# A change to a kernel

A Trainium2 kernel in raw Bass. Each change is traced through the code before it is run; then its result is given, and at the end why.

## The inputs

From the reference program:

~~~python
kernel_name = 'mk_recurrent_d1_jaxref_r8_f52d35'
~~~

The reference program's inputs, by name, type and shape:

~~~text
L0_attn_hidden_states: float32 [2, 1024, 512]
L0_attn_in_proj_w: float32 [512, 2048]
L0_attn_conv_w: float32 [1024, 4]
L0_attn_conv_b: float32 [1024]
L0_attn_x_proj_w: float32 [64, 1024]
L0_attn_dt_proj_w: float32 [1024, 32]
L0_attn_dt_bias: float32 [1024]
L0_attn_A_log: float32 [1024, 16]
L0_attn_D_param: float32 [1024]
L0_attn_out_proj_w: float32 [512, 1024]
L0_attn_dt_ln_w: float32 [32]
L0_attn_B_ln_w: float32 [16]
L0_attn_C_ln_w: float32 [16]
L0_ffn_gate_q: int32 [1376, 512]
L0_ffn_gate_scale: float32 [1376]
L0_ffn_gate_A: float32 [512, 32]
L0_ffn_gate_B: float32 [32, 1376]
L0_ffn_up_q: int32 [1376, 512]
L0_ffn_up_scale: float32 [1376]
L0_ffn_up_A: float32 [512, 32]
L0_ffn_up_B: float32 [32, 1376]
L0_ffn_down_q: int32 [512, 1376]
L0_ffn_down_scale: float32 [512]
L0_ffn_down_A: float32 [1376, 32]
L0_ffn_down_B: float32 [32, 512]
~~~

## The kernel

This version passes the check below. Parts that the changes do not touch are left out, as marked.

~~~python
from contextlib import ExitStack
import numpy as np
import concourse.bass as bass
from concourse import mybir
F32 = mybir.dt.float32
I32 = mybir.dt.int32
ALU = mybir.AluOpType
ACT = mybir.ActivationFunctionType
AX = mybir.AxisListType
P = 128
NB, L, H = 2, 1024, 512
D, NS, R, KC = 1024, 16, 32, 4
E = R + 2 * NS
I = 1376
IT = 11
IM = 126
HK, DB, TB = H // P, D // P, L // P
HALVES, DH = 2, DB // 2
CH = L // HALVES
JD = CH // P
LN_EPS, RMS_EPS = 1e-5, 1e-6
Q_ZERO, Q_STEP, LR_SCALE = 7.5, 0.005, 0.02
CW, CB, DTB, DP, AL = 0, KC, KC + 1, KC + 2, KC + 3
NCC = AL + NS
W_HALF = IT + DH
W_USES = DB + HALVES * W_HALF
FILL = 3
LATE = IT - FILL
STEPS = [("z", i, s) for i in range(DH) for s in range(2 * HK)] + [("d", j, s) for j in range(CH // P)
                                                                  for s in range(IT)]
QUARTERS = 4 * (NS - LATE)
def steps_of(p):
    return STEPS[len(STEPS) * p // QUARTERS:len(STEPS) * (p + 1) // QUARTERS]
def ends(p):
    done = []
    for kind, i, s in steps_of(p):
        if kind == "z" and s % HK == HK - 1:
            done.append(("z", i, s // HK))
# ... lines 39 to 48 stand in the diff
YG = 3
YD = TB - YA
Y_ORDER = [2, 0, 3, 4, 5, 1, 6, 7]
Y_POS = [Y_ORDER.index(tb) for tb in range(TB)]
TD_HALF = (NS - 1) * YD + TB
TC_HALF = (NS - 1) * YA
SCRATCH = 2048
LR_USES = 3 * IT
QD = 3
def prepared(m):
    return range(IT * m // (DB - 1), IT * (m + 1) // (DB - 1)) if m + 1 < DB else range(0)
A_USES = DB
M_HALF = 2 * IT + 2 * DH + JD
TH_HALF = DH + JD // 2
M_USES = HALVES * M_HALF + TB
def build(nc, x, w_in, chan, w_x, w_dt, ln_w, w_out, gu_q, gu_s, dn_q, dn_s, lr_a, lr_b, out):
    ctx = ExitStack()
    with ctx:
        def sb(name, shape, dt=F32):
            return ctx.enter_context(nc.sbuf_tensor(name, shape, dt))
        def sem(name):
            return ctx.enter_context(nc.semaphore(name))
        w_gu = nc.dram_tensor("w_gu_scratch", [IT, P, 2 * HK * IM], F32).ap()
        ss_rows = nc.dram_tensor("ss_rows_scratch", [NB, E, L], F32).ap()
        z_rows = nc.dram_tensor("z_scratch", [NB, DB, P, L], F32).ap()
        g_rows = nc.dram_tensor("g_scratch", [NB, L, H], F32).ap()
        xnT = sb("xnT", [P, HK, L])
        xc = sb("xc", [P, DB, L])
        dt = sb("dt", [P, DH, L])
        dtx = sb("dtx", [P, DH, L])
        yT = sb("yT", [P, TB, DH * P])
        hb = sb("hb", [P, 2 * DH, L])
        ub = sb("ub", [P, 2, L])
        bn = sb("bn", [P, 2, L])
        yc = sb("yc", [P, 3, YG, DH * P])
        hid = sb("hid", [P, IT, CH])
        w_dn = sb("w_dn", [P, IT, H])
        w_ts = sb("w_ts", [P, 2, 2 * HK * IM])
        th = sb("th", [P, 2, CH])
        ident = sb("ident", [P, P])
        cc = sb("cc", [P, DB, NCC])
        lnw = sb("lnw", [P, E])
        st = sb("st", [P, TB, 6])
        mv = sb("mv", [P, TB, 2])
        rs = sb("rs", [P, TB])
        nm = sb("nm", [P, TB])
        ssm = sb("ssm", [P, TB, E])
# ... lines 96 to 103 stand in the diff
        xt = hid[:, 0:TB, :]
        gt = dtx[:, :, :].rearrange("p i (s c) -> p (i s) c", c=H)
        hid_flat = hid[:, :, :].rearrange("p a c -> p (a c)")
        dt_flat = dt[:, :, :].rearrange("p a c -> p (a c)")
        dtx_flat = dtx[:, :, :].rearrange("p a c -> p (a c)")
        WT = 2 * HK * IM
        wf = hid_flat[:, 0:QD * WT].rearrange("p (t c) -> p t c", t=QD)
        qs = [a[:, t, 0:WT].bitcast(I32) for a in (ub, bn) for t in range(2)]
        la = hid_flat[0:3 * R, QD * WT:QD * WT + IT * IM]
        lb = dtx_flat[0:3 * R, 0:IT * IM]
        scales = dt_flat[:, 0:2 * IT * IM + H]
        w_is = w_ts[:, :, 0:HK * P].rearrange("p t (k j) -> p t k j", k=HK)
# ... lines 116 to 123 stand in the diff
        s_past = sem("s_past")
        s_const = sem("s_const")
        s_fc = sem("s_fc")
        s_ident = sem("s_ident")
        s_negA = sem("s_negA")
        s_prep = sem("s_prep")
        s_q = [sem(f"s_q{t}") for t in range(QD)]
        s_scl = sem("s_scl")
        s_lr = sem("s_lr")
        s_deq = sem("s_deq")
# ... lines 134 to 142 left out
        s_tact = sem("s_T_act")
# ... lines 144 to 155 left out
        s_wx = sem("s_wx")
        s_wdt = sem("s_wdt")
        s_xp = sem("s_xp")
        s_xr = sem("s_xr")
        s_xt = sem("s_xt")
        s_xpr = sem("s_xpr")
        s_sq = sem("s_sq")
        s_ms = sem("s_ms")
        s_rms = sem("s_rms")
        s_rinv = sem("s_rinv")
# ... lines 166 to 171 stand in the diff
        s_e = sem("s_e")
        s_e1 = sem("s_e1")
        s_ln = sem("s_ln")
        s_nd = sem("s_nd")
        s_rl = sem("s_rl")
        s_dt = sem("s_dt")
        s_dtx = sem("s_dtx")
        s_B = [sem("s_B0"), sem("s_B1")]
        s_u = sem("s_u")
        s_a = sem("s_a")
# ... lines 182 to 196 left out
        CREDITS = {
            "vector": [(s_af, 2), (s_mf, 2), (s_deq, QD), (s_lrr, 3), (s_xc, 2), (s_scan, 2),
                       (s_y, 1), (s_ybr, 1)],
            "scalar": [(s_tact, 2)] + [(s, 16) for s in s_wst],
# ... lines 201 to 206 left out
        def t_group(b, h, n, tb):
            return b * T_DVE + h * (NS * TB) + n * TB + tb
        def summed(b, h, n, tb):
            at = n * YD + tb if n < NS - 1 else (NS - 1) * YD + Y_POS[tb]
            return (b * HALVES + h) * TD_HALF + at
        def by_dve(n, tb):
            return n == NS - 1 or tb < YD
        def ring(n, e):
            return (2 * n + e) % 3
        def copied(b, h, n, tb):
            return (b * HALVES + h) * TC_HALF + n * YA + tb - YD
        def gathered(b, h, n):
            return 16 * ((b * HALVES + h) * (NS - 2) + n)
# ... lines 220 to 223 left out
        def landed(b, off):
            return b * (8 * W_USES) + 16 * (off // 2 + 1)
        def w_half(h, n):
            return DB + h * W_HALF + n
        def m_half(b, h, j):
            return b * M_USES + h * M_HALF + j
        def unit(b, h, n, i):
            return b * (HALVES * NS * DH) + h * NS * DH + n * DH + i
        def fg_use(b, h, n):
            return b * (HALVES * W_HALF) + h * W_HALF + n
        def m_late(b, h, kind, i, c):
            return m_half(b, h, 2 * IT + (2 * i + c if kind == "z" else 2 * DH + i))
        def th_done(b, h, kind, i, c):
            return (b * HALVES + h) * (IT + 2 * DH + JD) + IT + (2 * i + c if kind == "z" else 2 * DH + i) + 1
        def th_stored(b, h, n):
            return 16 * ((b * HALVES + h) * TH_HALF + n + 2)
        def soft_tmp(i):
            return dtx[:, i, :], [ub[:, 0, :], ub[:, 1, :], hb[:, DH, :], hb[:, DH + 3, :]][i]
        def log_tile(i):
            return psA[:, i, :] if i < 2 else soft_tmp(i)[1]
        def blk(b, h, i):
            return b * DB + h * DH + i
        def lr_bank(part):
            return psM[:, 1, :] if part == 0 else psT[:, part - 1, :]
        def b_loads(b, h, pair):
            return b * (16 * HALVES * NS // 2) + (16 * (h * NS // 2 + 1)) + pair * 16
        def give_credits(engine, name):
            for s, n in CREDITS[name]:
                engine.sem_inc(s, n)
        def after_wait(engine):
            engine.sem_inc(s_past, 1)
        block = ctx.enter_context(nc.Block())
        @block.sync
        def _(sp):
            give_credits(sp, "sync")
            def load_x(b):
# ... lines 260 to 266 stand in the diff
            def load_q(turn):
                t = turn % QD
                sp.wait_ge(s_deq, turn + 1)
                if turn % 2 == 0:
                    sp.dma_start(qs[t], gu_q[turn // 2]).then_inc(s_q[t], 16)
                else:
                    sp.dma_start(qs[t][0:IM, 0:H], dn_q[turn // 2]).then_inc(s_q[t], 16)
            load_x(0)
            sp.dma_start(cc[:, :, :], chan).then_inc(s_const, 16)
            sp.dma_start(lnw[:, :], ln_w.to_broadcast([P, E])).then_inc(s_const, 16)
            load_w_in(0, 0)
            sp.dma_start(scales[:, 0:2 * IT * IM], gu_s.to_broadcast([P, 2 * IT * IM])).then_inc(s_fc, 16)
            sp.dma_start(scales[:, 2 * IT * IM:], dn_s.to_broadcast([P, H])).then_inc(s_fc, 16)
# ... lines 280 to 286 left out
            for b in range(NB):
                for m in range(DB):
                    if m + 2 < DB:
                        load_w_in(b, m + 2)
                    if b == 0:
                        for j in prepared(m):
                            for turn in range(2 * j + QD, min(2 * j + QD + 2, 2 * IT)):
                                load_q(turn)
                def load_g(n, off, t):
                    sp.wait_ge(s_wp, w_use(b, off) + 1)
                    sp.dma_start(w_ts[:, t, :], w_gu[n]).then_inc(s_w[t], 16)
                if b == 0:
                    for t in range(QD):
# ... lines 300 to 308 stand in the diff
                        sp.wait_ge(s_u, unit(b, h, n, 0) + 4)
                        sp.dma_start(bn[:, t, :], ss_rows[b, bass.ds(n + R, 1), :].to_broadcast([P, L])).then_inc(s_B[t], 16)
                    def load_z(i):
                        off = w_half(h, IT + i)
                        sp.wait_ge(s_wp, w_use(b, off) + 1)
                        sp.dma_start(w_is[:, off % 2, :, :], w_in[DB + h * DH + i]).then_inc(s_w[off % 2], 16)
                    def store(kind, i, c):
                        t = c if kind == "z" else i % 2
                        sp.wait_ge(s_mf, m_late(b, h, kind, i, c) + 3)
                        if kind == "z":
                            place = z_rows[b, h * DH + i, :, c * CH:(c + 1) * CH]
# ... lines 320 to 331 stand in the diff
                        elif what[0] == "Z":
                            load_z(what[1])
                        elif what[0] == "G":
                            if h + 1 < HALVES:
                                load_g(what[1], w_half(h + 1, what[1]), w_half(h + 1, what[1]) % 2)
                        elif what[0] == "back":
                            sp.wait_ge(s_tfd, t_group(b, h, NS - 1, 0))
                            for t in range(2):
                                sp.wait_ge(s_ths[t], th_stored(b, h, DH - 1))
                            for i in range(DH):
                                sp.dma_start(hb[:, i, :], z_rows[b, h * DH + i]).then_inc(s_zl, 16)
# ... lines 343 to 350 stand in the diff
                                sp.dma_start(w_o, w_out).then_inc(s_wo, 16)
                        else:
                            store(*what)
                sp.wait_ge(s_u, unit(b, HALVES, 0, 0) + 8)
                for t in range(2):
                    sp.wait_ge(s_ths[t], th_stored(b, HALVES - 1, TH_HALF - 1))
                sp.dma_start(gt, g_rows[b].rearrange("(a p) h -> p a h", p=P)).then_inc(s_gl, 16)
                sp.wait_ge(s_fd, b * TB + TB)
                sp.dma_start(xt, x[b].rearrange("(a p) h -> p a h", p=P)).then_inc(s_xg, 16)
                if b + 1 < NB:
                    sp.wait_ge(s_tfd, t_group(b, HALVES, 0, 0))
                    load_small()
                    sp.wait_ge(s_yb, blk(b, HALVES, 0))
# ... lines 364 to 371 left out
        def _(pool):
            give_credits(pool, "gpsimd")
            pool.memset(ident[:, :], 0.0).then_inc(s_ident, 1)
            pool.wait_ge(s_ident, 1)
            pool.affine_select(out=ident[:, :], in_=ident[:, :], compare_op=ALU.not_equal, fill=1.0,
                               base=0, pattern=[[-1, P]], channel_multiplier=1).then_inc(s_ident, 1)
            def layer_norm(b):
                pool.wait_ge(s_nm, b + 1)
                after_wait(pool)
                for tb in range(TB):
                    pool.tensor_scalar(yT[:, tb, :], yT[:, tb, :], rs[:, tb:tb + 1], nm[:, tb:tb + 1],
                                       ALU.mult, ALU.add).then_inc(s_xn, 1)
            layer_norm(0)
            for b in range(NB):
                for h in range(HALVES):
                    def input(n, t, i):
                        pool.wait_ge(s_scan, unit(b, h, n, i) + 1)
                        pool.tensor_tensor(ub[:, i % 2, :], dtx[:, i, :], bn[:, t, :], ALU.mult).then_inc(s_u, 1)
                    pool.wait_ge(s_B[0], b_loads(b, h, 0))
                    for i in range(DH):
                        pool.wait_ge(s_dtx, blk(b, h, i) + 1)
                        input(0, 0, i)
                    def gather_y(n, e):
                        pool.wait_ge(s_tcp, copied(b, h, n, YD + e * YG + YG))
                        pool.wait_ge(s_yacc[e], gathered(b, h, n - 1))
                        pool.dma_start(yT[:, YD + e * YG:YD + e * YG + YG, :].rearrange("p a c -> p (a c)"),
                                       yc[:, ring(n, e), :, :].rearrange("p a c -> p (a c)"),
                                       accum_op=ALU.add).then_inc(s_yacc[e], 16)
                    for n in range(1, NS):
# ... lines 401 to 407 left out
                    gather_y(NS - 2, 1)
                pool.wait_ge(s_xg, 16 * b + 16)
                after_wait(pool)
                def add_x(tb):
                    pool.wait_ge(s_mf, m_half(b, HALVES, 0) + tb + 3)
                    pool.tensor_tensor(xt[:, tb, :], xt[:, tb, :], gt[:, tb, :], ALU.add).then_inc(s_o, 1)
# ... lines 414 to 418 left out
        def _(act):
            give_credits(act, "scalar")
            def layer_norm(b):
                act.wait_ge(s_mv, b * TB + TB)
                act.activation(rs[:, :], mv[:, :, 1], ACT.Sqrt, bias=LN_EPS).then_inc(s_std, 1)
                for tb in range(TB):
                    act.wait_ge(s_tfa, t_use(b, tb) + 1)
                    act.activation(xnT[:, :, tb * P:(tb + 1) * P],
                                   psT[:, tb % 2, :].rearrange("p (k t) -> p k t", k=HK),
                                   ACT.Copy).then_inc(s_tact, 1)
            act.wait_ge(s_const, 32)
            act.activation(negA, negA, ACT.Exp).then_inc(s_negA, 1)
            layer_norm(0)
            for b in range(NB):
                def start_conv(m):
                    act.wait_ge(s_wp, w_use(b, m) + 3)
                    act.wait_ge(s_xc, b * DB + m + 1)
                    act.activation(tmp[:, m % 2, :], psA[:, m % 2, :], ACT.Identity,
                                   bias=hc[:, m, KC:KC + 1], scale=hc[:, m, KC - 1:KC]).then_inc(s_acc, 1)
                act.wait_ge(s_prep, 1)
                act.wait_ge(s_y, b * DB + 1)
                start_conv(0)
                for m in range(DB):
                    act.wait_ge(s_af, a_use(b, m) + 3)
                    act.activation(xc[:, m, :], tmp[:, m % 2, :], ACT.Silu).then_inc(s_xc, 1)
                    if m + 1 < DB:
                        start_conv(m + 1)
                    if b == 0:
# ... lines 447 to 464 stand in the diff
                        e, w = soft_tmp(i)
                        v = psA[:, i % 2, :]
                        bias = cc[:, h * DH + i, DTB:DTB + 1]
                        act.wait_ge(s_dtp, k + 1)
# ... lines 469 to 475 stand in the diff
                        act.wait_ge(s_abs, k + 1)
                        act.activation(e, e, ACT.Exp, scale=-1.0).then_inc(s_e, 1)
                        act.wait_ge(s_e, k + 1)
                        if h and i == 2:
                            act.wait_ge(s_tfd, t_group(b, h, 0, 0))
                        act.activation(w, e, ACT.Identity, bias=1.0).then_inc(s_e1, 1)
                    def log(h, i):
                        k = blk(b, h, i)
                        act.wait_ge(s_e1, k + 1)
                        act.wait_ge(s_nd, k + 1)
                        act.activation(log_tile(i), soft_tmp(i)[1], ACT.Ln).then_inc(s_ln, 1)
                    def decay(n, i):
                        act.wait_ge(s_scan, unit(b, h, n, i) + 1)
                        act.activation(psA[:, i % 2, :], dt[:, i, :], ACT.Exp,
                                       scale=negA[:, h * DH + i, bass.ds(n, 1)]).then_inc(s_a, 1)
                    def tanh_gate(n, t):
                        act.wait_ge(s_fg, fg_use(b, h, n) + 1)
                        act.activation(th[0:IM, t, :], psM[0:IM, 0, :], ACT.Tanh, scale=0.5).then_inc(s_th, 1)
                    def scale_y(n, tb):
                        act.wait_ge(s_tfd, t_group(b, h, n, Y_POS[tb]) + 1)
                        if n == 0:
                            if h:
                                act.wait_ge(s_yb, blk(b, h, 0))
# ... lines 499 to 504 left out
                        act.activation(to, psT[:, Y_POS[tb] % 2, :], ACT.Copy,
                                       scale=ssm[:, tb, R + NS + n:R + NS + n + 1]).then_inc(s_tcp, 1)
                    def ahead(n):
                        tanh_gate(n, n % 2)
                    def tanh_late(kind, i, c):
                        t = c if kind == "z" else i % 2
                        if kind == "d":
                            act.wait_ge(s_fd, b * TB + h * JD + i + 1)
                        elif c == 0:
                            act.wait_ge(s_fg, fg_use(b, h, IT + i) + 1)
                        else:
                            act.wait_ge(s_wp, w_use(b, w_half(h, IT + i)) + 3)
                        if kind == "z" and i == 0:
                            n = IT - 1 - (IT - 1 - c) % 2
                            act.wait_ge(s_mf, m_half(b, h, 2 * n + 1) + 3)
                        else:
                            act.wait_ge(s_ths[t], th_stored(b, h, (i if kind == "z" else DH + i // 2) - 1))
                        act.activation(th[:, t, :], psM[:, t, :], ACT.Tanh, scale=0.5).then_inc(s_th, 1)
                    for t in range(2):
                        act.wait_ge(s_ths[t], th_stored(b, h, -1))
                    if h == 0:
                        ahead(0)
                        for i in range(DH):
# ... lines 528 to 534 stand in the diff
                        log(h, i)
                    if h:
                        ahead(0)
                    for i in range(DH):
                        act.wait_ge(s_dt, blk(b, h, i) + 1)
                        decay(0, i)
                        if i == 1:
                            ahead(2 - h)
                    if h:
                        ahead(2)
# ... lines 545 to 553 left out
                    for p in range(QUARTERS):
# ... lines 555 to 562 left out
                        if h + 1 < HALVES and LATE + p // 4 == NS - 1:
                            if p % 4 > 1:
                                one_plus_exp(h + 1, p % 4 - 2)
                            relu_abs(h + 1, p % 4)
# ... lines 567 to 571 left out
        def _(pe):
            give_credits(pe, "tensor")
            def layer_norm(b, tb):
                pe.wait_ge(s_xn, b * TB + tb + 1)
                pe.wait_ge(s_tact, t_use(b, tb) + 1)
                for k in range(HK):
                    mm = pe.transpose(psT[:, tb % 2, k * P:(k + 1) * P], yT[:, tb, k * P:(k + 1) * P], ident[:, :])
                mm.then_inc(s_tfa, 1)
            def in_proj(t, dst):
                for c in range(2):
                    for k in range(HK):
                        mm = pe.matmul(psA[:, dst, c * 512:(c + 1) * 512], w_is[:, t, k, :],
                                       xnT[:, k, c * 512:(c + 1) * 512], start=(k == 0), stop=(k == HK - 1))
                return mm
            def low_rank(j):
                pe.wait_ge(s_lrr, 3 * j + 3)
                at = slice(j * IM, (j + 1) * IM)
                for k in range(HK):
                    for gu in range(2):
                        rows = slice(gu * R, (gu + 1) * R)
                        mm = pe.matmul(lr_bank(gu)[:, k * IM:(k + 1) * IM], la[rows, k * P:(k + 1) * P],
                                       lb[rows, at], start=True, stop=True)
                        if k == HK - 1:
                            mm.then_inc(s_lr, 1)
                rows = slice(2 * R, 3 * R)
                pe.matmul(lr_bank(2)[0:IM, :], la[rows, at], lb[rows, 0:H], start=True, stop=True).then_inc(s_lr, 1)
            def gate_up(b, h, n, t, q, land):
                gu = q // 2
                if q == 0:
                    pe.wait_ge(s_w[t], land)
                if q % 2 == 0:
                    pe.wait_ge(s_mf, m_half(b, h, 2 * n + gu) + 1)
                for k in range(2 * (q % 2), 2 * (q % 2) + 2):
                    at = (gu * HK + k) * IM
                    mm = pe.matmul(psM[0:IM, gu, :], w_ts[:, t, at:at + IM],
                                   xnT[:, k, h * CH:(h + 1) * CH], start=(k == 0), stop=(k == HK - 1))
                if q % 2 == 1:
                    mm.then_inc(s_fg if gu == 0 else s_wp, 1)
# ... lines 610 to 612 left out
            for b in range(NB):
                pe.wait_ge(s_tact, t_use(b, TB) + 2)
                def x_part(m):
                    pe.wait_ge(s_w[m % 2], landed(b, m))
                    pe.wait_ge(s_af, a_use(b, m) + 1)
                    in_proj(m % 2, m % 2).then_inc(s_wp, 1)
                def x_proj(k):
                    pe.wait_ge(s_xc, b * DB + k + 3)
                    for c in range(2):
                        mm = pe.matmul(psM[c * E:(c + 1) * E, 0, :], wx[:, k, :], xc[:, k, c * CH:(c + 1) * CH],
                                       start=(k == 0), stop=(k == DB - 1))
                    return mm
# ... lines 625 to 636 left out
                            if j + 1 < IT:
                                low_rank(j + 1)
                    if m > 0:
                        x_proj(m - 1)
                x_proj(DB - 1).then_inc(s_xp, 1)
                if b == 0:
                    pe.wait_ge(s_lrr, LR_USES + 3)
                pe.wait_ge(s_xr, b + 1)
                for a in range(JD):
                    mm = pe.transpose(psT[:, 0, a * P:(a + 1) * P], xr[:, a * P:(a + 1) * P], ident[:, :])
# ... lines 647 to 675 stand in the diff
                        pe.wait_ge(s_ybr, blk(b, h - 1, i) + 1)
                        for tb in range(TB):
                            mm = pe.transpose(psT[:, tb // 4, tb % 4 * P:(tb % 4 + 1) * P],
                                              yT[:, tb, i * P:(i + 1) * P], ident[:, :])
                        mm.then_inc(s_yb, 1)
                    def turn(n, t, tb):
                        at = Y_POS[tb]
                        if at == 0:
                            pe.wait_ge(s_scan, unit(b, h, n, DH) + 2)
                            if h:
                                pe.wait_ge(s_ybr, blk(b, h, 0) + 1)
# ... lines 687 to 692 left out
                        for i in range(DH):
                            mm = pe.transpose(psT[:, at % 2, i * P:(i + 1) * P],
                                              hb[:, t * DH + i, tb * P:(tb + 1) * P], ident[:, :])
                        mm.then_inc(s_tfd, 1)
                    def z_part(i, step):
                        off = w_half(h, IT + i)
                        c, k = divmod(step, HK)
                        if step == 0:
                            pe.wait_ge(s_w[off % 2], landed(b, off))
                        if k == 0:
                            pe.wait_ge(s_mf, m_late(b, h, "z", i, c) + 1)
                        mm = pe.matmul(psM[:, c, :], w_is[:, off % 2, k, :], xnT[:, k, c * 512:(c + 1) * 512],
                                       start=(k == 0), stop=(k == HK - 1))
                        if k == HK - 1:
                            mm.then_inc(s_fg if c == 0 else s_wp, 1)
                    def down(j, k):
# ... lines 709 to 711 left out
                            pe.wait_ge(s_mf, m_half(b, h, 2 * IT - 1) + 3)
                        mm = pe.matmul(psM[:, j % 2, :], hid[0:IM, k, j * P:(j + 1) * P], w_dn[0:IM, k, :],
                                       start=(k == 0), stop=(k == IT - 1))
                        if k == IT - 1:
                            mm.then_inc(s_fd, 1)
                    if h == HALVES:
                        break
                    def ahead(n):
                        for q in range(4):
                            gate_up(b, h, n, w_half(h, n) % 2, q, landed(b, w_half(h, n)))
# ... lines 722 to 730 stand in the diff
                            gate_up(b, h, 0, w_half(h, 0) % 2, i, landed(b, w_half(h, 0)))
                    for n in range(1, FILL):
                        ahead(n)
                    for n in range(LATE):
                        for q in range(4):
                            turn(n, n % 2, Y_ORDER[2 * q])
                            turn(n, n % 2, Y_ORDER[2 * q + 1])
                            gate_up(b, h, n + FILL, w_half(h, n + FILL) % 2, q, landed(b, w_half(h, n + FILL)))
                    for p in range(QUARTERS):
                        n, q = LATE + p // 4, p % 4
                        if h + 1 < HALVES and n == NS - 1:
# ... lines 742 to 749 left out
                def out_part(tb, ks):
                    if ks[0] == 0:
                        pe.wait_ge(s_mf, m_half(b, HALVES, 0) + tb + 1)
                    for k in ks:
                        if tb == 0:
                            pe.wait_ge(s_y, b * DB + k + 2)
                        mm = pe.matmul(psM[:, tb % 2, :], xc[:, k, tb * P:(tb + 1) * P], w_o[:, k, :],
                                       start=(k == 0), stop=(k == DB - 1))
                    if ks[-1] == DB - 1:
                        mm.then_inc(s_sp, 1)
# ... lines 760 to 765 left out
                if b + 1 < NB:
                    pe.wait_ge(s_ybr, blk(b, HALVES, 0) + 1)
# ... lines 768 to 773 left out
        def _(dve):
# ... lines 775 to 777 left out
            psT_row = psT[:, :, :].rearrange("p a c -> p (a c)")
            def statistics(b):
# ... lines 780 to 782 left out
                for tb in range(TB):
                    dve.wait_ge(s_st, b * TB + tb + 1)
                    dve.bn_aggr(mv[:, tb, :], st[:, tb, :]).then_inc(s_mv, 1)
            def scale_shift(b):
                dve.wait_ge(s_std, b + 1)
                dve.reciprocal(rs[:, :], rs[:, :]).then_inc(s_rstd, 1)
                dve.wait_ge(s_rstd, b + 1)
                stt(nm[:, :], mv[:, :, 0], -1.0, rs[:, :], ALU.mult, ALU.mult).then_inc(s_nm, 1)
            def dequantise(j):
# ... lines 792 to 794 left out
                for gu in range(2):
                    sl = slice(gu * HK * IM, (gu + 1) * HK * IM)
                    at = (2 * j + gu) * IM
                    scale = scales[:, at:at + IM].rearrange("p (k i) -> p k i", k=1).to_broadcast([P, HK, IM])
                    ins = stt(wf[:, t, sl].rearrange("p (k i) -> p k i", k=HK),
                              qs[turn % QD][:, sl].rearrange("p (k i) -> p k i", k=HK), -Q_ZERO, scale, ALU.add, ALU.mult)
                ins.then_inc(s_deq, 1)
                turn += 1
                dve.wait_ge(s_q[turn % QD], 16 * (turn // QD) + 16)
                stt(w_dn[0:IM, j, :], qs[turn % QD][0:IM, 0:H], -Q_ZERO, scales[0:IM, 2 * IT * IM:], ALU.add,
                    ALU.mult).then_inc(s_deq, 1)
            def add_low_rank(j):
                dve.wait_ge(s_deq, 2 * j + 2 + QD)
                for gu in range(2):
                    w = wf[:, j % QD, gu * HK * IM:(gu + 1) * HK * IM]
                    dve.wait_ge(s_lr, 3 * j + gu + 1)
                    stt(w, lr_bank(gu)[:, 0:HK * IM], LR_SCALE, w, ALU.mult, ALU.add).then_inc(s_lrr, 1)
                w = w_dn[0:IM, j, :]
                dve.wait_ge(s_lr, 3 * j + 3)
                stt(w, lr_bank(2)[0:IM, :], LR_SCALE, w, ALU.mult, ALU.add).then_inc(s_lrr, 1)
            psT_row = psT[:, :, :].rearrange("p a c -> p (a c)")
# ... lines 816 to 818 left out
            dve.tensor_scalar(negA, negA, -1.0, None, ALU.mult).then_inc(s_prep, 1)
            scale_shift(0)
            dve.wait_ge(s_fc, 64)
            dve.tensor_scalar(scales, scales, Q_STEP, None, ALU.mult).then_inc(s_scl, 1)
            dve.wait_ge(s_scl, 1)
            for b in range(NB):
                def conv(m, t):
                    dve.wait_ge(s_acc, b * DB + m + 1)
                    for k in range(KC - 2, -1, -1):
                        lag = KC - 1 - k
                        if k < KC - 2:
                            dve.wait_ge(s_tap, b * (2 * DB) + 2 * m + lag - 1)
                        ins = stt(tmp[:, t, lag:L], psA[:, t, 0:L - lag], hc[:, m, k:k + 1], tmp[:, t, lag:L],
                                  ALU.mult, ALU.add)
                        ins.then_inc(s_tap if k else s_af, 1)
                for m in range(DB):
                    conv(m, m % 2)
                    if b == 0:
# ... lines 837 to 842 stand in the diff
                dve.tensor_reduce(ms[:, :, 1:3], sq_rows[:, :, R:E].rearrange("p a (g n) -> p a g n", g=2), AX.X,
                                  ALU.add).then_inc(s_ms, 1)
                dve.wait_ge(s_rms, 2 * b + 2)
                dve.reciprocal(ms[:, :, :], ms[:, :, :]).then_inc(s_rinv, 1)
# ... lines 847 to 858 stand in the diff
                        e, w = soft_tmp(i)
                        dve.wait_ge(s_e1, k + 1)
                        stt(e, w, -1.0, e, ALU.add, ALU.subtract).then_inc(s_nd, 1)
# ... lines 862 to 867 stand in the diff
                        dve.wait_ge(s_ln, k + 1)
                        dve.tensor_tensor(dt[:, i, :], log_tile(i), dt[:, i, :], ALU.add).then_inc(s_dt, 1)
                        dve.wait_ge(s_dt, k + 1)
                        dve.tensor_tensor(dtx[:, i, :], dt[:, i, :], xc[:, h * DH + i, :], ALU.mult).then_inc(s_dtx, 1)
                    def finish_y(i):
                        k, m = blk(b, h - 1, i), (h - 1) * DH + i
                        dve.wait_ge(s_yb, k + 1)
                        stt(xc[:, m, :], xc[:, m, :], cc[:, m, DP:DP + 1], psT_row, ALU.mult, ALU.add).then_inc(s_ybr, 1)
                        dve.wait_ge(s_zl, 16 * blk(b, h, 0))
                        dve.wait_ge(s_ybr, k + 2)
                        stt(xc[:, m, :], xc[:, m, :], 0.5, tmp[:, i, :], ALU.mult, ALU.mult).then_inc(s_y, 1)
                    def scan(n, t, i):
# ... lines 880 to 883 left out
                        dve.tensor_tensor_scan(hb[:, t * DH + i, :], psA[:, i % 2, :], ub[:, i % 2, :], 0.0,
                                               ALU.mult, ALU.add).then_inc(s_scan, 1)
                    def add_y(n, tb):
                        at = Y_POS[tb]
                        dve.wait_ge(s_tfd, t_group(b, h, n, at) + 1)
                        if n > 0:
# ... lines 890 to 893 left out
                            stt(yT[:, tb, :], psT[:, at % 2, :], ssm[:, tb, R + NS + n:R + NS + n + 1], yT[:, tb, :],
                                ALU.mult, ALU.add).then_inc(s_tdve, 1)
                        else:
                            dve.tensor_scalar(yT[:, tb, :], psT[:, at % 2, :], ssm[:, tb, R + NS:R + NS + 1], None,
                                              ALU.mult).then_inc(s_tdve, 1)
                    def silu_gate(n, t):
                        dve.wait_ge(s_th, (b * HALVES + h) * (IT + 2 * DH + JD) + n + 1)
                        stt(th[0:IM, t, :], th[0:IM, t, :], 1.0, psM[0:IM, 0, :], ALU.add, ALU.mult).then_inc(s_mf, 1)
                    def hidden(n, t):
                        dve.wait_ge(s_wp, w_use(b, n + w_half(h, 0)) + 3)
                        dve.wait_ge(s_mf, m_half(b, h, 2 * n) + 3)
                        stt(hid[0:IM, n, :], th[0:IM, t, :], 0.5, psM[0:IM, 1, :], ALU.mult, ALU.mult).then_inc(s_mf, 1)
                    def silu_late(kind, i, c):
                        t = c if kind == "z" else i % 2
                        dve.wait_ge(s_th, th_done(b, h, kind, i, c))
                        stt(th[:, t, :], th[:, t, :], 1.0, psM[:, t, :], ALU.add, ALU.mult).then_inc(s_mf, 1)
                    def slot(n):
                        for i in range(DH):
                            scan(n + 1, 1 - n % 2, i)
                            for tb in Y_ORDER[2 * i:2 * i + 2]:
                                if by_dve(n, tb):
                                    add_y(n, tb)
                            if i == DH - 1:
                                silu_gate(n + FILL, (n + FILL) % 2)
                            if i == 0:
                                hidden(n + FILL - 1, (n + FILL - 1) % 2)
                    if h == HALVES:
                        for i in range(DH):
# ... lines 922 to 939 stand in the diff
                        drive(3)
                        scan(0, 0, 2)
                        scan(0, 0, 3)
                    else:
                        lost(1, 1)
                        finish_y(0)
                        finish_y(1)
                        lost(1, 2)
                        finish_y(2)
                        lost(1, 3)
# ... lines 950 to 954 left out
                        hidden(0, 0)
# ... lines 956 to 960 left out
                        hidden(1, 1)
# ... lines 962 to 965 left out
                    else:
                        dve.wait_ge(s_yb, blk(b, h, 0))
                    for n in range(LATE):
                        slot(n)
                    for p in range(QUARTERS):
                        n, q = LATE + p // 4, p % 4
                        if n + 1 < NS:
# ... lines 973 to 980 left out
                        if p == 0:
                            hidden(IT - 1, (IT - 1) % 2)
                    if h + 1 < HALVES:
                        lost(h + 1, 0)
# ... lines 985 to 987 left out
                for tb in range(TB):
                    dve.wait_ge(s_sp, b * TB + tb + 1)
                    stt(gt[:, tb, :], psM[:, tb % 2, :], 0.5, gt[:, tb, :], ALU.mult, ALU.mult).then_inc(s_mf, 1)
# ... lines 991 to 994 left out
def kernel(**inputs):
# ... lines 996 to 1011 left out
    data = {
# ... lines 1013 to 1016 left out
        "w_dt": arr(A + "dt_proj_w").T,
# ... lines 1018 to 1029 left out
    args.append(nc.dram_tensor("out_dram", (NB, L, H), F32, kind="ExternalOutput").ap())
# ... lines 1031 to 1033 left out
~~~

## The check

Each version is built for the chip and then run in the instruction-level simulator with its race detector on. The run must end, and the outputs must be finite and agree with the reference within bounds. A version can fail by a data race, a semaphore race, a deadlock, NaN or inf, wrong values, a read of memory that it has not written, or a refusal by the build. The simulator fills memory that was never written with NaN and refuses most reads of bytes that still belong to an earlier tile. The race detector takes semaphore waits and drains, with what follows from them, as order. Queue order serves between TensorE's matmuls and transposes, except in the row-tile case below; on another engine it does not order a compute instruction's write after an earlier compute instruction's read, whatever the distance. It also counts as data races, when nothing orders them, two engines on one PSUM bank and 32-partition quadrant, reads included; two matmuls from different row tiles of one tiling mode into one bank and quadrant; and two Pool instructions in which different Q7 cores both read or both write the same 16 partitions, the cores being counted from each operand's start partition. A wait on an engine's compute instruction covers its earlier compute instructions. Most reads of SBUF or PSUM bytes last written under another tensor's name are refused, padding included.

## Change 1, to the kernel above

~~~diff
--- before.py
+++ after.py
@@ -39,10 +39,10 @@
         if kind == "d" and s == IT - 1:
             done.append(("d", i, 0))
     return done
-SP_LATE = [("B", 8), ("Z", 0), ("B", 9), ("Z", 1), ("B", 10), ("z", 0, 0), ("Z", 2), ("z", 0, 1), ("B", 11),
-           ("z", 1, 0), ("Z", 3), ("z", 1, 1), ("B", 12), ("z", 2, 0), ("z", 2, 1), ("B", 13), ("z", 3, 0),
-           ("z", 3, 1), ("G", 0), ("G", 1), ("B", 14), ("d", 0, 0), ("B", 15), ("w",), ("d", 1, 0), ("back",), ("W",), ("d", 2, 0),
-           ("d", 3, 0)]
+SP_LATE = [("B", 9), ("Z", 0), ("B", 10), ("Z", 1), ("B", 11), ("z", 0, 0), ("Z", 2), ("z", 0, 1),
+           ("B", 12), ("z", 1, 0), ("Z", 3), ("z", 1, 1), ("z", 2, 0), ("B", 13), ("z", 2, 1), ("z", 3, 0),
+           ("B", 14), ("z", 3, 1), ("G", 0), ("G", 1), ("B", 15), ("d", 0, 0), ("d", 1, 0), ("w",), ("back",), ("W",),
+           ("d", 2, 0), ("d", 3, 0)]
 T_ACT = TB + 2
 T_DVE = HALVES * NS * TB
 YA = 6
@@ -96,8 +96,9 @@
         ms = sb("ms", [P, TB, 3])
         tmp = hb
         wx = hb[:, DH, 0:DB * E].rearrange("p (k e) -> p k e", e=E)
-        ssT = hb[0:E, DH + 1, :]
-        wdt = hb[0:R, DH + 2, 0:D]
+        ssT = [hb[c * R:(c + 1) * R, DH + 1, 0:CH] for c in range(HALVES)]
+        wdt = [hb[c * R:(c + 1) * R, DH + 2, 0:DH * P] for c in range(HALVES)]
+        ssB = hb[0:NS, DH - 1, :]
         sq = hb[:, DH + 3, 0:TB * E].rearrange("p (c a e) -> p c a e", c=2, e=E)
         xr = hb[:, DH + 3, TB * E:TB * E + CH]
         w_o = dt[:, :, :].rearrange("p i (s c) -> p (i s) c", c=H)
@@ -116,8 +117,8 @@
         hc = cc[:, :, CW:CB + 1]
         negA = cc[:, :, AL:AL + NS]
         yc_first = yc[:, 0, :, :].rearrange("p a c -> p (a c)")
-        ssT1 = yc_first[0:R, 0:L]
-        wdt1 = yc_first[0:R, L:L + DH * P]
+        ssT1 = [yc_first[c * R:(c + 1) * R, 0:CH] for c in range(HALVES)]
+        wdt1 = [yc_first[c * R:(c + 1) * R, CH:CH + DH * P] for c in range(HALVES)]
         psA = ctx.enter_context(nc.psum_tensor("psA", [P, 2, L], F32))
         psT = ctx.enter_context(nc.psum_tensor("psT", [P, 2, 512], F32))
         psM = ctx.enter_context(nc.psum_tensor("psM", [P, 2, 512], F32))
@@ -166,6 +167,8 @@
         s_sn1 = sem("s_sn1")
         s_sn = sem("s_sn")
         s_bst = sem("s_bst")
+        s_bt = sem("s_bt")
+        s_bc = sem("s_bc")
         s_dtp = sem("s_dtp")
         s_dtr = sem("s_dtr")
         s_abs = sem("s_abs")
@@ -260,7 +263,8 @@
                 sp.dma_start(yT[:, :, :], x[b].rearrange("(a p) h -> p a h", p=P)).then_inc(s_x, 16)
             def load_small():
                 sp.dma_start(wx, w_x).then_inc(s_wx, 16)
-                sp.dma_start(wdt, w_dt).then_inc(s_wdt, 16)
+                for c in range(HALVES):
+                    sp.dma_start(wdt[c], w_dt[:, 0:DH * P]).then_inc(s_wdt, 16)
             def load_w_in(b, m):
                 sp.wait_ge(s_wp, w_use(b, m) + 1)
                 sp.dma_start(w_is[:, m % 2, :, :], w_in[m]).then_inc(s_w[m % 2], 16)
@@ -300,9 +304,12 @@
                         sp.wait_ge(s_wst[t], 16 + 16 * len(range(t, IT, QD)))
                 for t in range(2):
                     load_g(t, w_half(0, t), t)
+                sp.wait_ge(s_bc, b + 1)
+                sp.dma_start(ss_rows[b, R:R + NS, :], ssB).then_inc(s_bst, 16)
                 sp.wait_ge(s_tact, t_use(b, TB + 2) + 2)
-                sp.dma_start(ss_rows[b], ssT).then_inc(s_bst, 16)
-                sp.wait_ge(s_bst, 16 * b + 16)
+                for c in range(HALVES):
+                    sp.dma_start(ss_rows[b, 0:R, c * CH:(c + 1) * CH], ssT[c]).then_inc(s_bst, 16)
+                sp.wait_ge(s_bst, 48 * b + 48)
                 after_wait(sp)
                 for h in range(HALVES):
                     def load_b(n, t):
@@ -320,12 +327,13 @@
                         else:
                             place = g_rows[b, (h * JD + i) * P:(h * JD + i + 1) * P, :]
                         sp.dma_start(place, th[:, t, :]).then_inc(s_ths[t], 16)
+                    load_b(0, 0)
                     for n in range(2, FILL):
                         load_g(n, w_half(h, n), w_half(h, n) % 2)
                     with sp.Fori(0, LATE // 2) as g:
                         for t in range(2):
-                            load_b(2 * g + t, t)
                             load_g(2 * g + (FILL + t), 2 * g + (w_half(h, FILL) + t), (w_half(h, FILL) + t) % 2)
+                            load_b(2 * g + (1 + t), 1 - t)
                     for what in SP_LATE:
                         if what[0] == "B":
                             load_b(what[1], what[1] % 2)
@@ -343,8 +351,9 @@
                         elif what[0] == "w":
                             if h + 1 < HALVES:
                                 sp.wait_ge(s_yacc[1], gathered(b, h, NS - 3))
-                                sp.dma_start(wdt1, w_dt[:, DH * P:]).then_inc(s_wdt, 16)
-                                sp.dma_start(ssT1, ss_rows[b, 0:R, :]).then_inc(s_wdt, 16)
+                                for c in range(HALVES):
+                                    sp.dma_start(ssT1[c], ss_rows[b, 0:R, c * CH:(c + 1) * CH]).then_inc(s_wdt, 16)
+                                    sp.dma_start(wdt1[c], w_dt[:, DH * P:]).then_inc(s_wdt, 16)
                         elif what[0] == "W":
                             if h + 1 == HALVES:
                                 sp.wait_ge(s_a, unit(b, HALVES, 0, 0))
@@ -447,18 +456,19 @@
                         for j in prepared(m):
                             act.wait_ge(s_lrr, 3 * j + 5)
                             act.dma_start(w_gu[j], wf[:, j % QD, :]).then_inc(s_wst[j % QD], 16)
+                act.activation(rs[:, 0:1], mv[:, 0:1, 1], ACT.Sqrt, bias=LN_EPS).then_inc(s_past, 1)
                 act.wait_ge(s_xp, b + 1)
                 act.activation(xr, psM[:, 0, :], ACT.Copy).then_inc(s_xr, 1)
                 v = psT[:, 0, :].rearrange("p (a c e) -> p c a e", c=2, e=E)
                 act.wait_ge(s_xt, b + 1)
                 act.activation(sq, v, ACT.Square).then_inc(s_sq, 1)
-                act.activation(ssm[:, :, :].rearrange("p (c a) e -> p c a e", c=2), v, ACT.Copy).then_inc(s_xpr, 1)
                 act.wait_ge(s_ms, 2 * b + 2)
                 act.activation(ms[:, :, 0:1], ms[:, :, 0:1], ACT.Sqrt, bias=RMS_EPS, scale=1.0 / R).then_inc(s_rms, 1)
                 act.activation(ms[:, :, 1:3], ms[:, :, 1:3], ACT.Sqrt, bias=RMS_EPS, scale=1.0 / NS).then_inc(s_rms, 1)
+                act.activation(rs[:, 0:1], mv[:, 0:1, 1], ACT.Exp, scale=-1.0).then_inc(s_past, 1)
                 for t in range(2):
                     act.wait_ge(s_tfa, t_use(b, TB + t) + 1)
-                    act.activation(ssT[:, t * 512:(t + 1) * 512], psT[0:E, t, :], ACT.Copy).then_inc(s_tact, 1)
+                    act.activation(ssT[t], psT[t * R:(t + 1) * R, t, :], ACT.Copy).then_inc(s_tact, 1)
                 for h in range(HALVES):
                     def relu_abs(h, i):
                         k = blk(b, h, i)
@@ -469,7 +479,8 @@
                         if b and k % DB == 0:
                             act.wait_ge(s_o, b * TB)
                         act.activation(e, v, ACT.Abs, bias=bias).then_inc(s_abs, 1)
-                        act.activation(dt[:, i, :], v, ACT.Relu, bias=bias).then_inc(s_dtr, 1)
+                        if h:
+                            act.activation(dt[:, i, :], v, ACT.Relu, bias=bias).then_inc(s_dtr, 1)
                     def one_plus_exp(h, i):
                         k = blk(b, h, i)
                         e, w = soft_tmp(i)
@@ -528,7 +539,7 @@
                             relu_abs(0, i)
                     for i in range(2 * h, DH):
                         one_plus_exp(h, i)
-                        if h == 0 and i == 1:
+                        if h == 0 and i == 2:
                             ahead(1)
                     act.wait_ge(s_dtr, blk(b, h, DH))
                     for i in range(DH):
@@ -647,29 +658,35 @@
                 mm.then_inc(s_xt, 1)
                 for q in range(2):
                     gate_up(b, 0, 0, 0, q, landed(b, w_half(0, 0)))
-                pe.wait_ge(s_sn, b + 1)
+                pe.wait_ge(s_sn1, 2 * b + 1)
                 for t in range(2):
                     pe.wait_ge(s_tact, t_use(b, TB + t) + 1)
                     after_wait(pe)
                     for a in range(TB // 2):
-                        mm = pe.transpose(psT[0:E, t, a * P:(a + 1) * P], ssm[:, t * TB // 2 + a, :], ident[:, :])
+                        twice = ssm[:, t * TB // 2 + a:t * TB // 2 + a + 1, 0:R].to_broadcast([P, 2, R])
+                        mm = pe.transpose(psT[0:2 * R, t, a * P:(a + 1) * P], twice, ident[:, :])
                     mm.then_inc(s_tfa, 1)
                 pe.wait_ge(s_tact, t_use(b, TB + 2) + 2)
+                def turn_b_rows():
+                    pe.wait_ge(s_sn, b + 1)
+                    for a in range(TB):
+                        mm = pe.transpose(psT[0:NS, a // JD, a % JD * P:(a % JD + 1) * P], ssm[:, a, R:R + NS],
+                                          ident[:, :])
+                    mm.then_inc(s_bt, 1)
                 for h in range(HALVES + 1):
                     def dt_proj(h, i):
                         if i == 0:
-                            pe.wait_ge(s_wdt, b * 48 + 16 + 32 * h)
+                            pe.wait_ge(s_wdt, b * 96 + 32 + 64 * h)
                             pe.wait_ge(s_af, a_use(b, DB) + 2)
                         if h and i < 2:
                             pe.wait_ge(s_scan, unit(b, h, 0, i))
                         if i > 1:
+                            pe.wait_ge(s_abs, blk(b, h, i - 1))
                             pe.wait_ge(s_dtr, blk(b, h, i - 1))
-                        for c in range(2):
-                            if h:
-                                w, r = wdt1[:, i * P:(i + 1) * P], ssT1[:, c * 512:(c + 1) * 512]
-                            else:
-                                w, r = wdt[:, i * P:(i + 1) * P], ssT[0:R, c * 512:(c + 1) * 512]
-                            mm = pe.matmul(psA[:, i % 2, c * 512:(c + 1) * 512], w, r, start=True, stop=True)
+                        for c in range(HALVES):
+                            w, r = (wdt1[c], ssT1[c]) if h else (wdt[c], ssT[c])
+                            mm = pe.matmul(psA[:, i % 2, c * CH:(c + 1) * CH], w[:, i * P:(i + 1) * P], r,
+                                           start=True, stop=True)
                         mm.then_inc(s_dtp, 1)
                     def turn_back(i):
                         pe.wait_ge(s_tdve, summed(b, h, 0, 0))
@@ -722,9 +739,12 @@
                     if h == 0:
                         dt_proj(0, 0)
                         dt_proj(0, 1)
+                        turn_b_rows()
                         for i in range(2, DH):
-                            gate_up(b, 0, 0, 0, i, landed(b, w_half(0, 0)))
                             dt_proj(0, i)
+                        for q in range(2, 4):
+                            gate_up(b, 0, 0, 0, q, landed(b, w_half(0, 0)))
+                        pe.wait_ge(s_bc, b + 1)
                     else:
                         for i in range(DH):
                             turn_back(i)
@@ -837,6 +857,11 @@
                         for j in prepared(m):
                             dequantise(j)
                             add_low_rank(j)
+                dve.wait_ge(s_xt, b + 1)
+                dve.tensor_tensor(ssm[:, :, :].rearrange("p (c a) e -> p c a e", c=2),
+                                  psT[:, 0, :].rearrange("p (a c e) -> p c a e", c=2, e=E),
+                                  lnw[:, :].rearrange("p (c a e) -> p c a e", c=1, a=1).to_broadcast([P, 2, JD, E]),
+                                  ALU.mult).then_inc(s_xpr, 1)
                 dve.wait_ge(s_sq, b + 1)
                 sq_rows = sq.rearrange("p c a e -> p (c a) e")
                 dve.tensor_reduce(ms[:, :, 0:1], sq_rows[:, :, 0:R], AX.X, ALU.add).then_inc(s_ms, 1)
@@ -847,12 +872,9 @@
                 dve.wait_ge(s_rinv, b + 1)
                 dve.wait_ge(s_xpr, b + 1)
                 for g, (lo, hi) in enumerate([(0, R), (R, R + NS), (R + NS, E)]):
-                    dve.tensor_tensor(ssm[:, :, lo:hi], ssm[:, :, lo:hi],
-                                      ms[:, :, g:g + 1].to_broadcast([P, TB, hi - lo]), ALU.mult).then_inc(s_sn1, 1)
-                dve.wait_ge(s_sn1, 3 * b + 3)
-                dve.tensor_tensor(ssm[:, :, :], ssm[:, :, :],
-                                  lnw[:, :].rearrange("p (a e) -> p a e", a=1).to_broadcast([P, TB, E]), ALU.mult
-                                  ).then_inc(s_sn, 1)
+                    ins = dve.tensor_tensor(ssm[:, :, lo:hi], ssm[:, :, lo:hi],
+                                            ms[:, :, g:g + 1].to_broadcast([P, TB, hi - lo]), ALU.mult)
+                    ins.then_inc(s_sn if g == 2 else s_sn1, 1)
                 for h in range(HALVES + 1):
                     def lost(h, i):
                         k = blk(b, h, i)
@@ -862,6 +884,11 @@
                         dve.wait_ge(s_nd, k + 1)
                         dve.wait_ge(s_dtr, k + 1)
                         dve.tensor_tensor(dt[:, i, :], dt[:, i, :], e, ALU.subtract).then_inc(s_rl, 1)
+                    def relu(i):
+                        k = blk(b, 0, i)
+                        dve.wait_ge(s_dtp, k + 1)
+                        dve.tensor_scalar(dt[:, i, :], psA[:, i % 2, :], cc[:, i, DTB:DTB + 1], 0.0,
+                                          ALU.add, ALU.max).then_inc(s_dtr, 1)
                     def drive(i):
                         k = blk(b, h, i)
                         dve.wait_ge(s_rl, k + 1)
@@ -922,18 +949,24 @@
                             finish_y(i)
                         break
                     if h == 0:
+                        relu(0)
                         silu_gate(0, 0)
+                        relu(1)
+                        dve.wait_ge(s_bt, b + 1)
+                        dve.tensor_copy(ssB, psT_row[0:NS, :]).then_inc(s_bc, 1)
+                        relu(2)
+                        relu(3)
                         lost(0, 0)
                         dve.wait_ge(s_out, b * (TB * 16) + 16)
                         hidden(0, 0)
                         lost(0, 1)
+                        lost(0, 2)
                         silu_gate(1, 1)
-                        lost(0, 2)
                         lost(0, 3)
+                        hidden(1, 1)
                         drive(0)
                         drive(1)
                         scan(0, 0, 0)
-                        hidden(1, 1)
                         drive(2)
                         scan(0, 0, 1)
                         silu_gate(2, 0)
~~~

### Trace

1. The diff, in order.
 - `SP_LATE`: B entries now start at 9; Z, z, d, w and G entries move.
 - Aliases: `ssT`, `wdt`, `ssT1`, `wdt1` become pairs on partitions 0-31 and 32-63; new `ssB = hb[0:16, 3, :]`.
 - New semaphores `s_bt`, `s_bc`.
 - SP: `load_small` issues two wdt DMAs; the ss_rows store is split in three, with `s_bst` at 48 per batch; `load_b(0, 0)` is hoisted and the loop loads B 2g+1+t; "w" issues four DMAs.
 - ACT: two dummy activations on `rs[:, 0:1]`; the ssm Copy is removed; ssT copies cover 32 partitions each; Relu only for h=1; `ahead(1)` moves to i==2.
 - PE: waits `s_sn1`; doubled transposes; `turn_b_rows`; dt_proj on two row tiles; gate_up order changes.
 - DVE: psT bank 0 times lnw into ssm, incrementing `s_xpr`; the norm loop feeds `s_sn1` twice and `s_sn` once; new `relu(i)` reads psA; new `tensor_copy` to ssB.

2. B loads. LATE = 11-3 = 8, so g runs 0..3. After `load_b(0, 0)`, g=0 gives B1 in slot 1 and B2 in slot 0; g=1 gives B3 and B4; g=3 gives B7 and B8. SP_LATE continues at 9 (slot 1) through 15. Each of 0..15 is loaded once, with slot parity n%2. `load_g` still takes 3..10. Nothing is skipped or repeated.

3. `s_wdt`. Per batch there are 2 DMAs in load_small and 4 in "w", 6*16 = 96. PE waits `b*96 + 32 + 64*h`: b=0 h=0 gives 32, h=1 gives 96, b=1 h=0 gives 128. These are full totals, so a partial completion cannot meet them. `s_bst`: 3 DMAs per batch, and the wait is 48b+48. Consistent.

4. Doubled transpose. `ssm[:, t*4+a : +1, 0:R].to_broadcast([P, 2, R])` supplies 64 columns, so psT rows 0-31 and 32-63 both hold the R rows. ACT copies rows t*32..t*32+31 of bank t to the same partitions of hb slot 5. Both dt_proj operands for c=1 start at partition 32, and those for c=0 at 0. Do the two row tiles meet in one bank? psA[:, i%2, c*512:(c+1)*512] has 512 fp32 = 2 KiB, one bank per c, so c=0 uses banks 0 and 2 while c=1 uses 1 and 3. Different row tiles never share a bank. That question closes on the slice.

5. `s_sn1` and `s_sn`. DVE increments `s_sn1` after groups 0 and 1 (2b+1, 2b+2) and `s_sn` after group 2. PE waits 2b+1 before reading columns 0:R, which are group 0. `turn_b_rows` waits `s_sn` b+1 before reading columns 32:48; that wait on group 2 covers the earlier DVE instruction. The reordered product v*lnw*ms is the same product as before.

6. Does the B path hang? PE waits both `s_tact`, issues dt_proj 0 and 1, then `turn_b_rows`, giving `s_bt`. DVE does relu(0), silu_gate(0,0), relu(1), waits `s_bt`, copies, giving `s_bc`. silu_gate(0,0) needs ACT's tanh from `ahead(0)`, which needs q=0,1 of gate_up 0, issued earlier by PE. dt_proj(0, 2) waits `s_abs` and `s_dtr` at blk+1, supplied by ACT's Abs(0) and relu(0). SP waits `s_bc`, then stores ssB. No cycle appears. ssB in hb slot 3 is overwritten only by scan(0,0,3), which needs ub from B0, whose load follows `s_bst` 48b+48. Ordered.

7. The moved ssm product. DVE: `dve.wait_ge(s_xt, b + 1)`, then tensor_tensor reading `psT[:, 0, :]`, PSUM bank 0 of psT, all 128 partitions. It has one PSUM input and one SBUF input, which is legal. ACT, printed contiguously: `act.wait_ge(s_xt, b + 1)`, then `act.activation(sq, v, ACT.Square).then_inc(s_sq, 1)` with v = `psT[:, 0, :]`. Is there an order between the two? DVE's `dve.wait_ge(s_sq, b + 1)` stands after the tensor_tensor. ACT has no wait on `s_xpr`; after the Square its next wait is `s_ms`. Both are released by the same `s_xt` increment for b=0 and again for b=1. The bank is the same, all four quadrants are the same, and the engines differ. The Trainium skill's PSUM page says that ScalarE and VectorE reads of one bank and quadrant at once collide, and the check counts reads. The old code had ACT do both reads in sequence, and nothing replaces that. This one does not close.

8. relu against Abs, h=0. DVE: `dve.wait_ge(s_dtp, k + 1)` then reads `psA[:, i % 2, :]` for `dt`. ACT waits `s_dtp` k+1 and runs `act.activation(e, v, ACT.Abs, bias=bias)` with v = `psA[:, i % 2, :]`. For i=0, k=0, both wait for 1. relu(0) waits on no `s_abs`, and the printed Abs branch waits on no `s_dtr`; its only visible extra wait, `s_o`, is for b > 0. `lost(0, 0)` comes after all four relus. The same two banks are read by two engines without order, i=0..3. A second instance of the same fault.

9. Remaining places. The dummy activations write only rs column 0, whose earlier Pool reads precede `s_xn` and the first transposes, whose results ACT has used; the next layer norm rewrites rs. `s_past` is only incremented in the printed lines. `tensor_copy(ssB, psT_row[0:NS, :])` follows `s_bt`, and PE waits `s_bc` before moving on to later psT turns. Shapes of the lnw broadcast, [P, 2, 4, 64], match v and the ssm view.

10. Weighing. Counts, slots, row tiles and the new B path close, and no build refusal or cycle shows. The unordered ScalarE and VectorE reads of psT bank 0 (step 7) are met first, in batch 0, on every schedule as a missing order; the psA pair (step 8) follows. The forecast is a data race in the form of a PSUM bank conflict.

Verdict before the run: it fails with a data race (chance of passing: 4 in 100).

### Result

The version was refused by the build.

~~~text
AssertionError: matmul: the stationary operand (lhsT) lowers to [[512, 128], [0, 2], [1, 32]], which must be a [K, M] pattern with exactly one free dimension (got 3 dims including the partition dim); slice or rearrange lhsT so its free dims merge (the compiler back end: "RHS AP can only have one free dimension")
  line 1064, in kernel: build(nc, *args)
  line 582, in build: @block.tensor
  line 667, in _: mm = pe.transpose(psT[0:2 * R, t, a * P:(a + 1) * P], twice, ident[:, :])
~~~

## Trying a fix

The message says that the stationary operand of a transpose lowers to [[512, 128], [0, 2], [1, 32]]: 128 partitions, then two free dimensions. Step 512 is TB * E, and [0, 2] comes from `to_broadcast([P, 2, R])` over R = 32 columns. A step of 0 cannot merge with [1, 32], so the line `twice = ...` set the refusal off. The repair must supply a single free dimension and still fill partitions t*R to (t+1)*R of bank t. ACT copies only that block into `ssT[t]`, so one plain transpose written there is enough; the other copy has no reader. The other printed transposes take plain slices. The patch also closes the unordered PSUM reads of steps 7 and 8, which the refusal hid, by making DVE wait for `s_sq` and `s_abs`.

~~~diff
--- before.py
+++ after.py
@@ -664,6 +664,6 @@
                     after_wait(pe)
                     for a in range(TB // 2):
-                        twice = ssm[:, t * TB // 2 + a:t * TB // 2 + a + 1, 0:R].to_broadcast([P, 2, R])
-                        mm = pe.transpose(psT[0:2 * R, t, a * P:(a + 1) * P], twice, ident[:, :])
+                        mm = pe.transpose(psT[t * R:(t + 1) * R, t, a * P:(a + 1) * P],
+                                          ssm[:, t * TB // 2 + a, 0:R], ident[:, :])
                     mm.then_inc(s_tfa, 1)
                 pe.wait_ge(s_tact, t_use(b, TB + 2) + 2)
@@ -858,5 +858,5 @@
                             dequantise(j)
                             add_low_rank(j)
-                dve.wait_ge(s_xt, b + 1)
+                dve.wait_ge(s_sq, b + 1)
                 dve.tensor_tensor(ssm[:, :, :].rearrange("p (c a) e -> p c a e", c=2),
                                   psT[:, 0, :].rearrange("p (a c e) -> p c a e", c=2, e=E),
@@ -887,5 +887,5 @@
                     def relu(i):
                         k = blk(b, 0, i)
-                        dve.wait_ge(s_dtp, k + 1)
+                        dve.wait_ge(s_abs, k + 1)
                         dve.tensor_scalar(dt[:, i, :], psA[:, i % 2, :], cc[:, i, DTB:DTB + 1], 0.0,
                                           ALU.add, ALU.max).then_inc(s_dtr, 1)
~~~

The stationary operand becomes [[512, 128], [1, 32]], and its output lies on the partitions that ACT reads. The Square precedes the DVE product, and each Abs precedes its relu; both ACT instructions wait only on earlier work, so no cycle arises. Risks are the column tile at partition 32, the four-dimensional DVE product that the build had not reached, and left-out waits around `s_past`, `s_mf` and the reordered loads. These weigh less than the closed faults. Chance of passing: 72 in 100.

The patched version was refused by the build.

~~~text
DOES NOT COMPILE: (Matmult: I-4137)Source Kernel "kernel:"File "kernel.py",line 666 [INTERNAL_ERROR] [NCC_IBIR151] PSUM partition on transpose matrix multiplication outputs must be 0, got partition 32 instead!
[cut]
~~~

### A second try, on top of the first

The run shows that the first patch fell short. The stationary pattern is accepted now, but NCC_IBIR151 says that a transpose's output must start at PSUM partition 0 and got 32. The rest of the message is cut. Line 666 holds the patched `pe.transpose`: for t = 1, t * R = 32, so `psT[t * R:(t + 1) * R, ...]` starts at partition 32. ACT still needs the rows there, since its copy reads `psT[t * R:(t + 1) * R, t, :]`. The repair uses an instruction free of this rule. A plain `pe.matmul` with `ident` as moving operand computes ssm.T @ ident, the same rows, and `x_proj` already writes one at partition E = 64. Every other printed transpose writes from partition 0.

~~~diff
--- before.py
+++ after.py
@@ -664,6 +664,6 @@
                     after_wait(pe)
                     for a in range(TB // 2):
-                        mm = pe.transpose(psT[t * R:(t + 1) * R, t, a * P:(a + 1) * P],
-                                          ssm[:, t * TB // 2 + a, 0:R], ident[:, :])
+                        mm = pe.matmul(psT[t * R:(t + 1) * R, t, a * P:(a + 1) * P],
+                                       ssm[:, t * TB // 2 + a, 0:R], ident[:, :], start=True, stop=True)
                     mm.then_inc(s_tfa, 1)
                 pe.wait_ge(s_tact, t_use(b, TB + 2) + 2)
~~~

An ordinary matmul may write column tile 32, and its contraction still spans all 128 partitions, so no row tile is added. Each call is its own group over disjoint columns, so clearing the bank's bits loses no sum. The identity adds only zero products to finite values. The number of calls and the `s_tfa` increments are unchanged. The remaining risk is a fault behind the build, in the DVE product's shape or in a left-out wait. Chance of passing: 75 in 100.

The patched version passed the check.

The run confirms that the build accepts the matmul at partition 32 and that the patched version passes the check; it was not run on a chip. The patch cures the build fault. It gives up the doubled transpose, and the DVE product and `relu` may no longer overlap ACT's Square and Abs. No run tested the `s_sq` and `s_abs` hunks alone. Another place to mend is DVE's group 0 product, which could store both copies side by side in a tile with room for them, since the 64 columns of `ssm` are all in use.

## Why change 1 failed

The stationary operand must have exactly one free dimension, a rule that comes from the build's message. Before the change the transpose took `ssm[:, t * TB // 2 + a, :]`, 64 adjacent elements, which kept that rule, and it wrote `psT[0:E, ...]`. That start also kept the second rule, which the first try met: a transpose's output must start at PSUM partition 0. An ordinary matmul is not held to it.

On a chip. The build refuses this version, so no program exists and nothing reaches a chip.

The trace in hindsight. Step 4 went wrong. It says the broadcast "supplies 64 columns" and then follows only the output rows and the row tiles. It assumed that any operand with 64 columns is a legal stationary operand and never wrote out its steps. Step 10's "no build refusal" rests on that gap. Step 6 also says too much with "overwritten only by scan(0,0,3)": later scans with `t` = 0 and the "back" load write `hb` slot 3 too. They come after that scan, so the order it found stands.

Steps 7 and 8 rest on printed waits, but the build stops before any race can be met, so ranking them first was wrong. Whether the race detector would report them was not run. The patched version has neither: the product stands after `dve.wait_ge(s_sq, b + 1)`, and `relu` waits for `s_abs`.

To carry over. When a change feeds a broadcast or rearranged view to a matmul or transpose as the stationary operand, write out its step and count pairs and check that the free dimensions merge into one, before looking for races. For a transpose, check also that the output starts at PSUM partition 0.
